# A change to a kernel

A Trainium2 kernel in raw Bass. Each change is traced through the code before it is run; then its result is given, and at the end why.

## The inputs

From the reference program:

~~~python
kernel_name = 'mk_adaln_ffn_d2_seqx_r8_b1fe20'
~~~

The reference program's inputs, by name, type and shape:

~~~text
x: float32 [8, 128, 512]
itok_B_3_7: int32 [8]
itok_B_1_7: int32 [8]
L0_cond_weight: float32 [8, 512, 512]
L0_ffn_weight: float32 [512, 512]
L0_ffn_bias: float32 [512]
L0_ffn_lora_A: float32 [3, 16, 512]
L0_ffn_lora_B: float32 [3, 512, 16]
L0_ffn_lora_start_indices: int32 [4]
L1_cond_weight: float32 [512, 512]
L1_cond_bias: float32 [512]
L1_cond_lora_a_weights: float32 [8, 16, 512]
L1_cond_lora_b_weights: float32 [8, 512, 16]
L1_cond_scaling_factors: float32 [8]
L1_ffn_W: float32 [512, 512]
L1_ffn_b: float32 [512]
L1_ffn_A: float32 [512, 32]
L1_ffn_Bmat: float32 [32, 512]
L1_ffn_LiMEs: float32 [8, 32]
~~~

## The kernel

This version passes the check below. Parts that the changes do not touch are left out, as marked.

~~~python
from contextlib import ExitStack
import concourse.bass as bass
from concourse import mybir
F32 = mybir.dt.float32
F32R = mybir.dt.float32r
I32 = mybir.dt.int32
ALU = mybir.AluOpType
ACT = mybir.ActivationFunctionType
AX = mybir.AxisListType
P = 128
EPS = 1e-6
GAMMA = 0.5
SOFT_TOPK_TEMP = 0.5
ALPHA = 16.0
NB, S, D = 8, 128, 512
C = D // P
NP = NB // 2
NL0, R0 = 3, 16
NL1, R1 = 8, 16
K0, K1 = NL0 * R0, NL1 * R1
R, NE = 32, 8
NS = R + 2 * NE
SCALING = ALPHA / R
EARLY = {"small": C * NS, "b1": C * K1, "b2c": C, "s": 1, "b3": 1}
AL = {"a_t": C * P, "l_t": NE}
MIDDLE = {"bias": D, "a0": C * K0, "b0": D, "b1c": C}
# ... lines 27 to 30 left out
    at = 0
# ... lines 32 to 35 left out
def build(nc, id0, ids, x, W0, W1, W23, early, al, middle, late, out):
    NW = W0.shape[0]
    ctx = ExitStack()
    with ctx:
        def sb(name, shape, dt=F32):
            return ctx.enter_context(nc.sbuf_tensor(name, shape, dt))
        def sem(name):
            return ctx.enter_context(nc.semaphore(name))
        RING = 3
        w_in = sb("w_in", [P, RING, C * D])
        w_hi = sb("w_hi", [P, 2, C, D], F32R)
        w_lo = sb("w_lo", [P, 2, C, D], F32R)
        w1_hi = sb("w1_hi", [P, C, D], F32R)
        w1_lo = sb("w1_lo", [P, C, D], F32R)
        m_hi = sb("m_hi", [P, C, D], F32R)
        m_lo = sb("m_lo", [P, C, D], F32R)
        x_in = sb("x_in", [P, NP, C, 2 * S])
        x_hi = sb("x_hi", [P, NP, C, 2 * S], F32R)
        x_lo = sb("x_lo", [P, NP, C, 2 * S], F32R)
        c0_row = sb("c0_row", [P, 2, D])
        c0_hi = sb("c0_hi", [P, 2, C, 2 * S], F32R)
        c0_lo = sb("c0_lo", [P, 2, C, 2 * S], F32R)
# ... lines 58 to 61 left out
        a0_t = sb("a0_t", [P, C, 2 * K0], F32R)
        b0_hi = sb("b0_hi", [2 * K0, D], F32R)
# ... lines 64 to 66 left out
        be_hi = sb("be_hi", [K1, D], F32R)
        be_lo = sb("be_lo", [K1, D], F32R)
        ae = sb("ae", [P, C, 2 * NS], F32R)
        bes = sb("bes", [K1, 2 * NS], F32R)
        bm_parts = sb("bm_parts", [P, D], F32R)
        l_diag = sb("l_diag", [NB * NE, NB, R])
        early_t = sb("early_t", [P, width(EARLY)])
        middle_t = sb("middle_t", [P, width(MIDDLE)])
# ... lines 75 to 83 stand in the diff
        group_f = sb("group_f", [P, 3])
        ids_f = sb("ids_f", [P, NB + NL0 + 1])
# ... lines 86 to 92 left out
        r2d = sb("r2d", [2, 2])
# ... lines 94 to 104 left out
        small = early_t[:, place(EARLY, "small")].rearrange("p (c n) -> p c n", n=NS)
        b1_t = early_t[:, place(EARLY, "b1")].rearrange("p (c k) -> p c k", k=K1)
        b2_c = early_t[:, place(EARLY, "b2c")]
        s_c = early_t[:, place(EARLY, "s")]
        b3_c = early_t[:, place(EARLY, "b3")]
        bias_all = middle_t[:, place(MIDDLE, "bias")]
        a0_f = middle_t[:, place(MIDDLE, "a0")].rearrange("p (c k) -> p c k", k=K0)
        b0_f = middle_t[0:2 * K0, place(MIDDLE, "b0")]
# ... lines 113 to 115 left out
        l_rep = late_t[0:NB * NE, place(LATE, "lr")]
        x3 = x_in[:, NP - 1].rearrange("p c s -> p (c s)")
        be_f, bes_f = x3[:, 0:D], x3[:, D:D + NS]
        ae_f = x3[:, D + NS:D + NS + C * NS].rearrange("p (c n) -> p c n", n=NS)
        x2 = x_in[:, NP - 2].rearrange("p c s -> p (c s)")
        al_t = x2[0:R, 0:width(AL)]
# ... lines 122 to 127 stand in the diff
        free = [w_in[:, n] for n in range(RING)]
        z_t = free[0][0:2 * NS, 0:NB * S]
        zr = free[0][:, NB * S:NB * (S + NS)].rearrange("p (b n) -> p b n", n=NS)
        zp = free[0][:, NB * (S + NS):NB * (S + NS + R)].rearrange("p (b r) -> p b r", r=R)
        w_tok = free[0][0:NB * NE, NB * (S + NS + R):NB * (S + NS + R) + S]
        zs = free[1][:, 0:NB * P].rearrange("p (b g r) -> p b g r", b=NB, g=4)
        z_parts = c0_hi[:, 0].rearrange("p c s -> p (c s)").rearrange("p (b s) -> p b s", b=NB)
# ... lines 135 to 146 stand in the diff
        a0_hi_done, a0_done = sem("a0_hi_done"), sem("a0_done")
        b0_hi_done, b0_done = sem("b0_hi_done"), sem("b0_done")
# ... lines 149 to 158 stand in the diff
        low0_ready, low0_hi_done, low0_lo_done = sem("low0_ready"), sem("low0_hi_done"), sem("low0_lo_done")
        low1_ready, low1_hi_done, low1_lo_done = sem("low1_ready"), sem("low1_hi_done"), sem("low1_lo_done")
        y_ready, x1_summed = sem("y_ready"), sem("x1_summed")
        x1_hi_done, x1_lo_done = sem("x1_hi_done"), sem("x1_lo_done")
        al_ready, small_done = sem("al_ready"), sem("small_done")
        small_hi_done, small_lo_done = sem("small_hi_done"), sem("small_lo_done")
        bias_ready, be_ready, smalls_ready = sem("bias_ready"), sem("be_ready"), sem("smalls_ready")
        bias_done, be_scaled, be_done, ae_saved = sem("bias_done"), sem("be_scaled"), sem("be_done"), sem("ae_saved")
        ae_ready, aet_ready, aet_saved = sem("ae_ready"), sem("aet_ready"), sem("aet_saved")
        ae_summed, ae_done, bsm_step = sem("ae_summed"), sem("ae_done"), sem("bsm_step")
        bes_saved, bes_summed, bes_done = sem("bes_saved"), sem("bes_summed"), sem("bes_done")
# ... lines 170 to 173 left out
        rb_ready, lg_step, sub_done, ex_done = sem("rb_ready"), sem("lg_step"), sem("sub_done"), sem("ex_done")
# ... lines 175 to 183 left out
        def columns(step):
            return slice(0, D) if step < NB - 1 else slice(D // 2 * (step - NB + 1), D // 2 * (step - NB + 2))
        def f32(ap):
            return ap.bitcast(F32)
        def w23_in(c, which):
            at = 2 * D * (c % 2) + D * which
            return w_in[:, c // 2, at:at + D]
# ... lines 191 to 262 stand in the diff
                sp.dma_start(out[b][:, at], out_sb[:, b % 4, at]).then_inc(out_stored[b % 4], 16)
            for n in range(4):
# ... lines 265 to 303 stand in the diff
                                    channel_multiplier=1).then_inc(ldiag_step, 1)
            pool.wait_ge(ldiag_step, 1)
# ... lines 306 to 337 stand in the diff
                nc.scalar.copy(m_hi[:, m], bank[m][:]).then_inc(m_hi_done, 1)
            def low0_high(i):
# ... lines 340 to 343 left out
                for j in range(2):
                    at = slice(S * j, S * (j + 1))
                    last = nc.scalar.activation(low0_hi[:, at], bank[6][0:2 * K0, at], ACT.Copy,
                                                scale=mask0[0:2 * K0, 2 * i + j:2 * i + j + 1])
                last.then_inc(low0_hi_done, 1)
            def low1_high(i):
                act.wait_ge(low1_ready, i + 1)
                for j in range(2):
                    b = 2 * i + j
                    last = nc.scalar.activation(low1_hi[:, b], bank[7][:, S * j:S * (j + 1)], ACT.Copy,
# ... lines 354 to 359 stand in the diff
                    act.wait_ge(c0t_ready, b - 1)
                act.wait_ge(c0_ready, b + 1)
                nc.scalar.copy(c0_row[:, b % 2], bank[b % 2][:]).then_inc(c0_saved, 1)
            def c0_high(b):
                if b >= 4:
                    act.wait_ge(y_ready, 2 * (b // 2 - 1))
                act.wait_ge(c0t_ready, b + 1)
                nc.scalar.copy(tok(c0_hi[:, (b // 2) % 2], b),
                               bank[2 + b % 2][:].rearrange("p (c s) -> p c s", s=S)).then_inc(c0t_hi_done, 1)
# ... lines 369 to 410 stand in the diff
            nc.scalar.copy(bes[:, 0:NS], bes_f).then_inc(bes_saved, 1)
            act.wait_ge(ae_summed, 1)
            nc.scalar.copy(ae[:, :, 0:NS], ae_f).then_inc(ae_saved, 1)
            nc.scalar.copy(bm_parts[:], bm4).then_inc(bm_hi_done, 1)
            for i in range(1, NP):
# ... lines 416 to 440 left out
            nc.scalar.activation(gate[:], gate[:], ACT.Exp, scale=-1.0 / SOFT_TOPK_TEMP).then_inc(gate_exp, 1)
            act.wait_ge(zp_hi_done, 1)
            hi2 = f32(zp_hi[:]).unsqueeze(2).to_broadcast([P, NB, 2, R])
            nc.scalar.copy(zs[:, :, 0:2, :], hi2).then_inc(zs_hi_done, 1)
            act.wait_ge(zst_ready, 1)
            nc.scalar.copy(z_parts[:, 0:4], bank[4][:].rearrange("p (b s) -> p b s", s=S)).then_inc(zst_saved, 1)
            act.wait_ge(zst_ready, 2)
# ... lines 448 to 461 stand in the diff
                dve.wait_ge(c0t_hi_done, b + 1)
                nc.vector.tensor_tensor(tok(c0_lo[:, (b // 2) % 2], b),
                                        bank[2 + b % 2][:].rearrange("p (c s) -> p c s", s=S),
                                        f32(tok(c0_hi[:, (b // 2) % 2], b)), ALU.subtract).then_inc(c0t_lo_done, 1)
            def low0_low(i):
# ... lines 467 to 469 left out
                for j in range(2):
                    at = slice(S * j, S * (j + 1))
                    last = nc.vector.scalar_tensor_tensor(low0_lo[:, at], bank[6][0:2 * K0, at],
                                                          mask0[0:2 * K0, 2 * i + j:2 * i + j + 1],
                                                          f32(low0_hi[:, at]), ALU.mult, ALU.subtract)
                last.then_inc(low0_lo_done, 1)
            def low1_low(i):
                dve.wait_ge(low1_hi_done, i + 1)
                for j in range(2):
                    b = 2 * i + j
                    last = nc.vector.scalar_tensor_tensor(low1_lo[:, b], bank[7][:, S * j:S * (j + 1)],
                                                          mask1[:, b:b + 1], f32(low1_hi[:, b]),
                                                          ALU.mult, ALU.subtract)
                last.then_inc(low1_lo_done, 1)
            def small_saved(i):
                dve.wait_ge(zt_ready, i + 1)
                nc.vector.tensor_scalar(z_t[:, 2 * S * i:2 * S * (i + 1)],
                                        bank[ZT_BANK[i]][0:2 * NS, 0:2 * S],
                                        bias_small[:, 0:1], None, ALU.add).then_inc(zt_saved, 1)
            def m_low(m):
# ... lines 490 to 500 stand in the diff
                    y = bank[4 + h][:, 2 * S * (m % 2):2 * S * (m % 2 + 1)]
                    last = nc.vector.scalar_tensor_tensor(x_in[:, i, m], y, bias1_c[:, m:m + 1], x_in[:, i, m],
                                                          ALU.add, ALU.add)
                last.then_inc(x1_summed, 1)
            steps = [0]
            def masks():
                def step(ins):
                    steps[0] += 1
                    ins.then_inc(mask_step, 1)
                dve.wait_ge(iota_done, 1)
                step(nc.vector.tensor_copy(part_f[:], iota_i[:, 0:1]))
                step(nc.vector.tensor_copy(batch_f[:], iota_i[:, 1:1 + NB]))
                dve.wait_ge(ids_landed, 16)
                step(nc.vector.tensor_copy(ids_f[:], ids_i[:]))
                step(nc.vector.tensor_scalar(iota_i[:, 0:1], iota_i[:, 0:1], 4, None, ALU.logical_shift_right))
                dve.wait_ge(mask_step, steps[0])
                step(nc.vector.tensor_copy(group_f[:, 0:1], iota_i[:, 0:1]))
                step(nc.vector.tensor_scalar(group_f[:, 1:2], part_f[:], float(K0), float(-NL0), ALU.is_ge, ALU.mult))
                starts_f = ids_f[:, NB:]
                step(nc.vector.tensor_tensor(started[:], starts_f.unsqueeze(1).to_broadcast([P, NB, NL0 + 1]),
                                             batch_f[:].unsqueeze(2).to_broadcast([P, NB, NL0 + 1]), ALU.is_le))
                dve.wait_ge(mask_step, steps[0])
                step(nc.vector.tensor_reduce(seg_f[:], started[:], AX.X, ALU.add))
                step(nc.vector.scalar_tensor_tensor(group_f[:, 2:3], group_f[:, 0:1], 2.0, group_f[:, 1:2],
                                                    ALU.add, ALU.add))
                dve.wait_ge(mask_step, steps[0])
                nc.vector.tensor_scalar(mask0[:], seg_f[:], group_f[:, 2:3], None, ALU.is_equal)
# ... lines 528 to 561 stand in the diff
            nc.vector.tensor_reduce(bias_small[:], bank[4][0:2 * NS, 2 * NS:2 * NS + 2], AX.X,
                                    ALU.add).then_inc(bsm_step, 1)
# ... lines 564 to 590 stand in the diff
                    dve.wait_ge(bm_hi_done, 1)
                    for a in (1, 3):
                        at = slice(R * a, R * (a + 1))
# ... lines 594 to 602 stand in the diff
                                            ALU.subtract).then_inc(bes_done, 1)
                    dve.wait_ge(ae_saved, 2)
# ... lines 605 to 611 stand in the diff
            low0_low(NP - 1)
            low1_low(NP - 2)
            x1_sum(NP - 1, 0)
            x1_sum(NP - 1, 1)
            def small_sum(h):
                dve.wait_ge(zr_ready, h + 1)
                ps = bank[ZR_BANK[h]][:, 0:4 * 2 * NS].rearrange("p (b n) -> p b n", n=2 * NS)
                nc.vector.tensor_copy(zr[:, 4 * h:4 * h + 4], ps[:, :, 0:NS]).then_inc(zr_step, 1)
# ... lines 620 to 626 stand in the diff
            small_saved(3)
            small_sum(1)
            dve.wait_ge(zr_done, 2)
            nc.vector.tensor_reduce(top[:], zr[:, :, R:NS].rearrange("p b (g e) -> p g b e", g=2), AX.XY, ALU.max,
# ... lines 631 to 639 left out
            nc.vector.tensor_scalar(r2d[:], ident[0:2, 0:2], r2[:, 0:1], GAMMA, ALU.mult, ALU.mult).then_inc(r_done, 1)
            dve.wait_ge(rb_ready, 1)
            nc.vector.tensor_copy(r_b[:], bank[4][:, S:S + 2]).then_inc(lg_step, 1)
            dve.wait_ge(lg_step, 1)
            nc.vector.tensor_scalar(lgd[:], zr[:, :, R + NE:NS], r_b[:, 1:2], None, ALU.mult).then_inc(lg_step, 1)
            dve.wait_ge(lg_step, 2)
            nc.vector.scalar_tensor_tensor(lg[:], zr[:, :, R:R + NE], r_b[:, 0:1], lgd[:], ALU.mult,
                                           ALU.add).then_inc(lg_step, 1)
# ... lines 648 to 701 left out
        def _(pe):
            mm = nc.tensor.matmul
            def product(o, parts, start=True, stop=True):
                for n, (st, mv) in enumerate(parts):
                    ins = mm(o, st, mv, start=start and n == 0, stop=stop and n == len(parts) - 1)
                return ins
            def three(hi, lo, mhi, mlo):
                return [(hi, mhi), (hi, mlo), (lo, mhi)]
            def wide(o, at, parts):
                for n, (st, mv) in enumerate(parts):
                    ins = mm(o[:, at:at + mv.shape[-1]], st, mv, start=n == 0, stop=n == len(parts) - 1)
                return ins
            def layer_a(b):
                i = b // 2
                if b >= 2:
                    pe.wait_ge(c0_saved, b - 1)
                else:
                    pe.wait_ge(m_lo_done, b + 1)
                pe.wait_ge(x_hi_done, i + 1)
# ... lines 721 to 727 stand in the diff
                    last = product(bank[b % 2][:], parts, start=h == 0, stop=h == 1)
                last.then_inc(c0_ready, 1)
            def turn_c0(b):
                pe.wait_ge(c0_saved, b + 1)
                if b >= 2:
                    pe.wait_ge(c0t_lo_done, b - 1)
                elif b == 1:
                    pe.wait_ge(m_lo_done, C)
                else:
                    pe.wait_ge(ae_summed, 1)
                for c in range(C):
                    last = nc.tensor.transpose(bank[2 + b % 2][:, S * c:S * (c + 1)], chunk(c0_row[:, b % 2], c),
                                               ident[:])
                last.then_inc(c0t_ready, 1)
            def low0(i):
# ... lines 743 to 748 left out
                parts = []
                for c in range(C):
                    parts += [(a0_t[:, c], c0_hi[:, i % 2, c]), (a0_t[:, c], c0_lo[:, i % 2, c])]
                product(bank[6][0:2 * K0, 0:2 * S], parts).then_inc(low0_ready, 1)
            def layer_b(i, h):
                if i >= 1:
# ... lines 755 to 762 stand in the diff
                else:
                    pe.wait_ge(ae_saved, 1)
                for m in (2 * h, 2 * h + 1):
                    o = bank[4 + h][:, 2 * S * (m % 2):2 * S * (m % 2 + 1)]
                    parts = []
# ... lines 768 to 772 left out
                    last = product(o, three(chunk(b0_hi[:], m), chunk(b0_lo[:], m), low0_hi[:], low0_lo[:]),
                                   start=False)
                last.then_inc(y_ready, 1)
            def low1(i):
                pe.wait_ge(x1_lo_done, 2 * i + 2)
                if i >= 1:
                    pe.wait_ge(low1_lo_done, i)
                else:
                    pe.wait_ge(a1_done, 1)
                    pe.wait_ge(be_scaled, 1)
                parts = []
                for c in range(C):
# ... lines 785 to 791 stand in the diff
                pe.wait_ge(w3_lo_done, c + 1)
                for m in range(C):
                    mm(bank[m][:], chunk(w_hi[:, 1, c], m), w1_lo[:, c], start=False, stop=False)
# ... lines 795 to 807 stand in the diff
            pe.wait_ge(small_lo_done, 1)
            parts = []
# ... lines 810 to 834 stand in the diff
                last = nc.tensor.transpose(bank[2][:, 2 * NS * c:2 * NS * (c + 1)], chunk(ae_rows, c),
# ... lines 836 to 845 stand in the diff
                layer_b(i - 1, 0)
                turn_c0(2 * i)
                layer_a(2 * i + 1)
                layer_b(i - 1, 1)
                turn_c0(2 * i + 1)
            def small_outputs(i):
                parts = []
# ... lines 853 to 856 left out
                product(bank[ZT_BANK[i]][0:2 * NS, 0:2 * S], parts).then_inc(zt_ready, 1)
            def turn_small(i):
# ... lines 859 to 863 left out
                if i % 2 == 1:
                    last.then_inc(zr_ready, 1)
# ... lines 866 to 886 left out
            pe.wait_ge(x1_summed, 2 * NP - 1)
            small_outputs(2)
            pe.wait_ge(low0_lo_done, NP)
            turn_small(0)
            turn_small(1)
            pe.wait_ge(be_done, 1)
# ... lines 893 to 895 left out
            pe.wait_ge(x1_summed, 2 * NP)
# ... lines 897 to 903 left out
            nc.tensor.transpose(bank[4][0:2, 0:S], top[:], ident[:]).then_inc(topt_ready, 1)
# ... lines 905 to 911 stand in the diff
            nc.tensor.transpose(bank[5][0:NB * NE, 0:S], wgt[:].rearrange("p b e -> p (b e)"),
                                ident[:]).then_inc(wt_ready, 1)
# ... lines 914 to 921 left out
            for b in range(NB):
                last = nc.tensor.transpose(bank[4 + b // 4][:, S * (b % 4):S * (b % 4 + 1)],
                                           zs[:, b].rearrange("p g r -> p (g r)"), ident[:])
                if b % 4 == 3:
                    last.then_inc(zst_ready, 1)
# ... lines 927 to 936 left out
ZR_BANK = [6, 2]
OUT_BANK = [0, 1, 3, 2, 7, 6, 0, 1, 3]
# ... lines 939 to 955 left out
    small = np.zeros((P, C, NS), np.float32)
# ... lines 957 to 961 left out
    ids = np.concatenate([v["itok_B_1_7"], v["L0_ffn_lora_start_indices"]]).astype(np.int32)
# ... lines 963 to 988 left out
~~~

## The check

Each version is built for the chip and then run in the instruction-level simulator with its race detector on. The run must end, and the outputs must be finite and agree with the reference within bounds. A version can fail by a data race, a semaphore race, a deadlock, NaN or inf, wrong values, a read of memory that it has not written, or a refusal by the build. The simulator fills memory that was never written with NaN and refuses most reads of bytes that still belong to an earlier tile.

## Change 1, to the kernel above

~~~diff
--- before.py
+++ after.py
@@ -75,9 +75,11 @@
         late_t = sb("late_t", [P, width(LATE)])
         bias_small = sb("bias_small", [2 * NS, 1])
         b2_parts = sb("b2_parts", [P, C, 2], F32R)
+        warm = sb("warm", [P, D], mybir.dt.bfloat16)
         ident = sb("ident", [P, P])
         ident_r = sb("ident_r", [P, P], F32R)
-        ones2 = sb("ones2", [2, P])
+        ones_f = sb("ones_f", [P, P])
+        ones_r = sb("ones_r", [P, P], F32R)
         ids_i = sb("ids_i", [P, NB + NL0 + 1], I32)
         iota_i = sb("iota_i", [P, 1 + NB], I32)
         part_f = sb("part_f", [P, 1])
@@ -122,6 +124,9 @@
         a_t = al_t[:, place(AL, "a_t")].rearrange("p (c k) -> p c k", k=P)
         l_t = al_t[:, place(AL, "l_t")]
         ae_rows = c0_row[0:2 * NS, 1]
+        bw = c0_row[:, 0]
+        bw_hi = c0_lo[:, 0, 0:2].rearrange("p c s -> p (c s)")
+        bw_lo = c0_lo[:, 0, 2:4].rearrange("p c s -> p (c s)")
         b1_hi = c0_hi[:, 1, 0:2].rearrange("p c s -> p (c s)").rearrange("p (c k) -> p c k", k=K1)
         b1_lo = c0_hi[:, 1, 2:4].rearrange("p c s -> p (c s)").rearrange("p (c k) -> p c k", k=K1)
         small_parts = c0_hi[:, 0, :, 0:2 * NS]
@@ -135,12 +140,16 @@
         out_sb = free[2].rearrange("p (n d) -> p n d", d=D)
         bank = [ctx.enter_context(nc.psum_tensor(f"bank{n}", [P, D], F32)) for n in range(8)]
         w23_landed = [sem(f"w23_landed{c}") for c in range(C)]
-        w_landed = [[sem(f"w_landed{n}_{h}") for h in range(2)] for n in range(RING)]
+        w2_0_landed = sem("w2_0_landed")
+        w_landed = [[sem(f"w_landed{b}_{h}") for h in range(2)] for b in range(NB)]
+        w1_landed = [sem(f"w1_landed{h}") for h in range(2)]
         x_landed = [sem(f"x_landed{i}") for i in range(NP)]
         early_landed, al_landed, ids_landed = sem("early_landed"), sem("al_landed"), sem("ids_landed")
         middle_landed, late_landed = sem("middle_landed"), sem("late_landed")
         out_stored = [sem(f"out_stored{n}") for n in range(4)]
         ident_zero, ident_done, iota_done = sem("ident_zero"), sem("ident_done"), sem("iota_done")
+        warm_done, ones_r_done = sem("warm_done"), sem("ones_r_done")
+        bw_step, bw_hi_done, bw_lo_done = sem("bw_step"), sem("bw_hi_done"), sem("bw_lo_done")
         ones_done, ldiag_step = sem("ones_done"), sem("ldiag_step")
         ident_r_done, bm_hi_done, bm_done = sem("ident_r_done"), sem("bm_hi_done"), sem("bm_done")
         mask_step, masks_done = sem("mask_step"), sem("masks_done")
@@ -149,10 +158,10 @@
         a1_hi_done, a1_done = sem("a1_hi_done"), sem("a1_done")
         b1_hi_done, b1_lo_done = sem("b1_hi_done"), sem("b1_lo_done")
         b2_hi_done, b2_lo_done = sem("b2_hi_done"), sem("b2_lo_done")
-        w2_hi_done, w2_lo_done = sem("w2_hi_done"), sem("w2_lo_done")
+        w2_hi0_done, w2_hi_done, w2_lo_done = sem("w2_hi0_done"), sem("w2_hi_done"), sem("w2_lo_done")
         w3_hi_done, w3_lo_done = sem("w3_hi_done"), sem("w3_lo_done")
-        w_hi_done, w_lo0_done, w_lo1_done = sem("w_hi_done"), sem("w_lo0_done"), sem("w_lo1_done")
-        w1_hi_done, w1_lo0_done, w1_lo1_done = sem("w1_hi_done"), sem("w1_lo0_done"), sem("w1_lo1_done")
+        w_hi_done, w_lo_done = sem("w_hi_done"), sem("w_lo_done")
+        w1_hi_done, w1_lo_done = sem("w1_hi_done"), sem("w1_lo_done")
         x_hi_done, x_lo_done = sem("x_hi_done"), sem("x_lo_done")
         c0_ready, c0_saved = sem("c0_ready"), sem("c0_saved")
         c0t_ready, c0t_hi_done, c0t_lo_done = sem("c0t_ready"), sem("c0t_hi_done"), sem("c0t_lo_done")
@@ -191,72 +200,41 @@
         order = [0, 1, "w1"] + list(range(2, NB))
         def w_slot(b):
             n = order.index(b)
-            return (n + 2) % RING, 16 * (n // RING + 1)
+            return (n + 2) % RING
         def raw(b, h):
             half = C * D // 2
-            return w_in[:, w_slot(b)[0], half * h:half * (h + 1)].rearrange("p (c d) -> p c d", d=D)
+            return w_in[:, w_slot(b), half * h:half * (h + 1)].rearrange("p (c d) -> p c d", d=D)
         def part(ap, h):
             return ap[:, 2 * h:2 * h + 2]
         block = ctx.enter_context(nc.Block())
         @block.sync
         def _(sp):
-            which = {}
-            def read_ids(batches):
-                for b in batches:
-                    which[b] = sp.value_load(id0[0:1, b:b + 1], min_val=0, max_val=NW - 1)
             def load_x(i):
                 sp.dma_start(x_in[:, i].rearrange("p c s -> p (c s)"), x[i]).then_inc(x_landed[i], 16)
-            def load_w(b):
-                slot = w_slot(b)[0]
-                n = order.index(b)
-                if n in (1, 2):
-                    sp.wait_ge(w2_lo_done, 2 * n)
-                    sp.wait_ge(w3_lo_done, 2 * n)
-                elif n >= 3 and order[n - 3] == "w1":
-                    sp.wait_ge(w1_hi_done, 2)
-                    sp.wait_ge(w1_lo0_done, 1)
-                    sp.wait_ge(w1_lo1_done, 1)
-                elif n >= 3:
-                    sp.wait_ge(w_hi_done, 2 * order[n - 3] + 2)
-                    sp.wait_ge(w_lo0_done, order[n - 3] + 1)
-                    sp.wait_ge(w_lo1_done, order[n - 3] + 1)
-                half = C * D // 2
-                for h in range(2):
-                    dst = w_in[:, slot, half * h:half * (h + 1)]
-                    if b == "w1":
-                        sp.dma_start(dst, W1[:, half * h:half * (h + 1)]).then_inc(w_landed[slot][h], 16)
-                    else:
-                        src = W0[bass.ds(which[b], 1), :, half * h:half * (h + 1)]
-                        sp.dma_start(dst.unsqueeze(1), src.rearrange("w p n -> p w n")).then_inc(w_landed[slot][h], 16)
             for c in range(C):
                 at = 2 * D * (c % 2)
-                sp.dma_start(w_in[:, c // 2, at:at + 2 * D], W23[c]).then_inc(w23_landed[c], 16)
-            sp.dma_start(al_t, al).then_inc(al_landed, 16)
-            sp.dma_start(early_t[:], early).then_inc(early_landed, 16)
-            sp.dma_start(ids_i[:], ids).then_inc(ids_landed, 16)
+                if c == 0:
+                    sp.dma_start(w_in[:, 0, D:2 * D], W23[0][:, D:2 * D]).then_inc(w23_landed[0], 16)
+                    sp.dma_start(w_in[:, 0, 0:D], W23[0][:, 0:D]).then_inc(w2_0_landed, 16)
+                else:
+                    sp.dma_start(w_in[:, c // 2, at:at + 2 * D], W23[c]).then_inc(w23_landed[c], 16)
             load_x(0)
-            read_ids((0, 1))
-            load_w(0)
-            load_w(1)
-            load_w("w1")
+            slot, half = w_slot("w1"), C * D // 2
+            sp.wait_ge(w2_lo_done, 4)
+            sp.wait_ge(w3_lo_done, 4)
+            sp.wait_ge(bw_step, 4)
+            for h in range(2):
+                sp.dma_start(w_in[:, slot, half * h:half * (h + 1)],
+                             W1[:, half * h:half * (h + 1)]).then_inc(w1_landed[h], 16)
             sp.dma_start(middle_t[:], middle).then_inc(middle_landed, 16)
             load_x(1)
-            read_ids((2, 3))
-            load_w(2)
             sp.dma_start(late_t[:], late).then_inc(late_landed, 16)
-            load_w(3)
-            read_ids((4, 5))
-            load_w(4)
             sp.wait_ge(al_ready, 1)
             load_x(2)
-            read_ids((6, 7))
-            load_w(5)
             sp.wait_ge(be_done, 1)
             sp.wait_ge(bes_done, 1)
             sp.wait_ge(ae_done, 1)
             load_x(3)
-            load_w(6)
-            load_w(7)
             for step in range(NB + 1):
                 b, at = min(step, NB - 1), columns(step)
                 sp.wait_ge(out_done, step + 1)
@@ -265,39 +243,38 @@
                 sp.wait_ge(out_stored[n], 32 if n < 3 else 48)
         @block.gpsimd
         def _(pool):
+            def load_w(b):
+                which = pool.value_load(id0[0:1, b:b + 1], min_val=0, max_val=NW - 1)
+                slot = w_slot(b)
+                n = order.index(b)
+                if n == 1:
+                    pool.wait_ge(w2_lo_done, 2)
+                    pool.wait_ge(w3_lo_done, 2)
+                    pool.wait_ge(bw_step, 2)
+                elif n >= 3 and order[n - 3] == "w1":
+                    pool.wait_ge(w1_hi_done, 2)
+                    pool.wait_ge(w1_lo_done, 2)
+                elif n >= 3:
+                    pool.wait_ge(w_hi_done, 2 * order[n - 3] + 2)
+                    pool.wait_ge(w_lo_done, 2 * order[n - 3] + 2)
+                half = C * D // 2
+                for h in range(2):
+                    dst = w_in[:, slot, half * h:half * (h + 1)]
+                    src = W0[bass.ds(which, 1), :, half * h:half * (h + 1)]
+                    pool.dma_start(dst.unsqueeze(1), src.rearrange("w p n -> p w n")).then_inc(w_landed[b][h], 16)
+            pool.dma_start(ids_i[:], ids).then_inc(ids_landed, 16)
+            pool.dma_start(al_t, al).then_inc(al_landed, 16)
+            pool.dma_start(early_t[:], early).then_inc(early_landed, 16)
+            nc.gpsimd.iota(iota_i[:, 0:1], [[0, 1]], base=0, channel_multiplier=1)
+            nc.gpsimd.iota(iota_i[:, 1:1 + NB], [[1, NB]], base=0, channel_multiplier=0).then_inc(iota_done, 1)
+            load_w(0)
             nc.gpsimd.memset(ident[:], 0.0).then_inc(ident_zero, 1)
             pool.wait_ge(ident_zero, 1)
             nc.gpsimd.affine_select(out=ident[:], in_=ident[:], compare_op=ALU.not_equal, fill=1.0, base=0,
                                     pattern=[[-1, P]], channel_multiplier=1).then_inc(ident_done, 1)
-            nc.gpsimd.memset(ones2[:], 1.0).then_inc(ones_done, 1)
-            nc.gpsimd.iota(iota_i[:, 0:1], [[0, 1]], base=0, channel_multiplier=1)
-            nc.gpsimd.iota(iota_i[:, 1:1 + NB], [[1, NB]], base=0, channel_multiplier=0).then_inc(iota_done, 1)
-            def x_low(i):
-                pool.wait_ge(x_hi_done, i + 1)
-                nc.gpsimd.tensor_tensor(x_lo[:, i], x_in[:, i], f32(x_hi[:, i]), ALU.subtract).then_inc(x_lo_done, 1)
-            def x1_low(i, h):
-                pool.wait_ge(x1_hi_done, 2 * i + h + 1)
-                nc.gpsimd.tensor_tensor(part(x_lo[:, i], h), part(x_in[:, i], h), f32(part(x_hi[:, i], h)),
-                                        ALU.subtract).then_inc(x1_lo_done, 1)
-            def w_low(b):
-                if b >= 2:
-                    pool.wait_ge(c0_ready, b - 1)
-                elif b == 1:
-                    pool.wait_ge(ae_ready, 1)
-                pool.wait_ge(w_hi_done, 2 * b + 2)
-                nc.gpsimd.tensor_tensor(part(w_lo[:, b % 2], 1), raw(b, 1), f32(part(w_hi[:, b % 2], 1)),
-                                        ALU.subtract).then_inc(w_lo1_done, 1)
-            x_low(0)
-            w_low(0)
-            w_low(1)
-            pool.wait_ge(bias_ready, 1)
-            pool.wait_ge(w1_hi_done, 2)
-            nc.gpsimd.tensor_tensor(part(w1_lo[:], 1), raw("w1", 1), f32(part(w1_hi[:], 1)),
-                                    ALU.subtract).then_inc(w1_lo1_done, 1)
-            x_low(1)
-            w_low(2)
-            pool.wait_ge(be_scaled, 2)
-            nc.gpsimd.tensor_tensor(be_lo[:], be_f, f32(be_hi[:]), ALU.subtract).then_inc(be_done, 1)
+            nc.gpsimd.memset(ones_f[:], 1.0).then_inc(ones_done, 1)
+            load_w(1)
+            load_w(2)
             pool.wait_ge(late_landed, 16)
             nc.gpsimd.affine_select(out=l_diag[:], in_=l_rep.unsqueeze(1).to_broadcast([NB * NE, NB, R]),
                                     compare_op=ALU.is_ge, fill=0.0, base=0, pattern=[[-NE, NB], [0, R]],
@@ -306,32 +283,25 @@
             nc.gpsimd.affine_select(out=l_diag[:], in_=l_diag[:], compare_op=ALU.is_ge, fill=0.0,
                                     base=NE - 1, pattern=[[NE, NB], [0, R]],
                                     channel_multiplier=-1).then_inc(ldiag_step, 1)
-            for i in range(1, NP):
-                w_low(2 * i + 1)
-                if i + 1 < NP:
-                    x_low(i + 1)
-                    w_low(2 * i + 2)
-                x1_low(i - 1, 0)
-                x1_low(i - 1, 1)
+            for b in range(3, NB):
+                load_w(b)
         @block.scalar
         def _(act):
             def x_high(i):
                 act.wait_ge(x_landed[i], 16)
                 nc.scalar.copy(x_hi[:, i], x_in[:, i]).then_inc(x_hi_done, 1)
             def w_high(b, half=range(2)):
-                slot, landed = w_slot(b)
                 for h in half:
                     if b >= 2 and h == 0:
                         act.wait_ge(c0_ready, b - 1)
                     elif b == 1 and h == 0:
                         act.wait_ge(ae_ready, 1)
-                    act.wait_ge(w_landed[slot][h], landed)
+                    act.wait_ge(w_landed[b][h], 16)
                     nc.scalar.copy(part(w_hi[:, b % 2], h), raw(b, h)).then_inc(w_hi_done, 1)
             def w1_high():
-                slot, landed = w_slot("w1")
-                act.wait_ge(bias_ready, 1)
+                act.wait_ge(be_ready, 1)
                 for h in range(2):
-                    act.wait_ge(w_landed[slot][h], landed)
+                    act.wait_ge(w1_landed[h], 16)
                     nc.scalar.copy(part(w1_hi[:], h), raw("w1", h)).then_inc(w1_hi_done, 1)
             def m_high(m):
                 act.wait_ge(m_ready, m + 1)
@@ -354,6 +324,8 @@
                                                 scale=mask1[:, b:b + 1])
                 last.then_inc(low1_hi_done, 1)
             def save_c0(b):
+                if b == 0:
+                    act.wait_ge(bw_lo_done, 1)
                 if b == 1:
                     act.wait_ge(aet_ready, 1)
                 if b >= 2:
@@ -369,42 +341,46 @@
             def x1_high(i, h):
                 act.wait_ge(x1_summed, 2 * i + h + 1)
                 nc.scalar.copy(part(x_hi[:, i], h), part(x_in[:, i], h)).then_inc(x1_hi_done, 1)
-            act.wait_ge(ident_done, 1)
-            nc.scalar.copy(ident_r[:], ident[:]).then_inc(ident_r_done, 1)
             for c in range(C):
                 act.wait_ge(w23_landed[c], 16)
                 nc.scalar.copy(w1_hi[:, c], w23_in(c, 1)).then_inc(w3_hi_done, 1)
-                nc.scalar.copy(w_hi[:, 1, c], w23_in(c, 0)).then_inc(w2_hi_done, 1)
-            act.wait_ge(early_landed, 16)
+                if c >= 1:
+                    nc.scalar.copy(w_hi[:, 1, c], w23_in(c, 0)).then_inc(w2_hi_done, 1)
+                if c == 1:
+                    act.wait_ge(early_landed, 16)
+                    act.wait_ge(al_ready, 1)
+                    nc.scalar.copy(small[:, :, R + NE:NS],
+                                   bank[4][:, 0:C * NE].rearrange("p (c e) -> p c e", e=NE)).then_inc(small_done, 1)
+                    act.wait_ge(small_done, 1)
+                    nc.scalar.copy(small_parts[:, :, 0:NS], small).then_inc(small_hi_done, 1)
             nc.scalar.copy(b1_hi, b1_t).then_inc(b1_hi_done, 1)
-            act.wait_ge(al_ready, 1)
-            nc.scalar.copy(small[:, :, R + NE:NS],
-                           bank[4][:, 0:C * NE].rearrange("p (c e) -> p c e", e=NE)).then_inc(small_done, 1)
-            act.wait_ge(small_done, 1)
-            nc.scalar.copy(small_parts[:, :, 0:NS], small).then_inc(small_hi_done, 1)
+            act.wait_ge(ident_done, 1)
+            nc.scalar.copy(ident_r[:], ident[:]).then_inc(ident_r_done, 1)
             x_high(0)
             w_high(0)
+            act.wait_ge(bw_step, 4)
+            nc.scalar.copy(bw_hi, bw).then_inc(bw_hi_done, 1)
             for m in range(C):
                 m_high(m)
             w_high(1)
             act.wait_ge(ae_ready, 1)
             nc.scalar.copy(ae_rows, bank[5][0:2 * NS, :]).then_inc(ae_saved, 1)
+            save_c0(0)
             act.wait_ge(be_ready, 1)
             nc.scalar.activation(be_f, bank[7][:], ACT.Copy, scale=s_c).then_inc(be_scaled, 1)
             act.wait_ge(be_scaled, 1)
             nc.scalar.copy(be_hi[:], be_f).then_inc(be_scaled, 1)
-            w1_high()
+            w_high(2)
+            save_c0(1)
+            c0_high(0)
             act.wait_ge(smalls_ready, 1)
             nc.scalar.activation(bes_f, bank[4][:, 0:NS], ACT.Copy, scale=s_c).then_inc(bes_saved, 1)
+            w1_high()
             x_high(1)
             act.wait_ge(middle_landed, 16)
             nc.scalar.copy(a0_t[:, :, 0:K0], a0_f).then_inc(a0_hi_done, 1)
-            save_c0(0)
+            c0_high(1)
             nc.scalar.copy(b0_hi[:], b0_f).then_inc(b0_hi_done, 1)
-            w_high(2)
-            save_c0(1)
-            c0_high(0)
-            c0_high(1)
             act.wait_ge(late_landed, 16)
             nc.scalar.copy(a1_hi[:], a1_f).then_inc(a1_hi_done, 1)
             act.wait_ge(bes_summed, 1)
@@ -448,14 +424,18 @@
             nc.scalar.copy(z_parts[:, 4:8], bank[5][:].rearrange("p (b s) -> p b s", s=S)).then_inc(zst_saved, 1)
         @block.vector
         def _(dve):
+            def x_low(i):
+                dve.wait_ge(x_hi_done, i + 1)
+                nc.vector.tensor_tensor(x_lo[:, i], x_in[:, i], f32(x_hi[:, i]), ALU.subtract).then_inc(x_lo_done, 1)
             def w_low(b):
                 if b >= 2:
                     dve.wait_ge(c0_ready, b - 1)
                 elif b == 1:
                     dve.wait_ge(ae_ready, 1)
-                dve.wait_ge(w_hi_done, 2 * b + 1)
-                nc.vector.tensor_tensor(part(w_lo[:, b % 2], 0), raw(b, 0), f32(part(w_hi[:, b % 2], 0)),
-                                        ALU.subtract).then_inc(w_lo0_done, 1)
+                for h in range(2):
+                    dve.wait_ge(w_hi_done, 2 * b + h + 1)
+                    nc.vector.tensor_tensor(part(w_lo[:, b % 2], h), raw(b, h), f32(part(w_hi[:, b % 2], h)),
+                                            ALU.subtract).then_inc(w_lo_done, 1)
             def c0_low(b):
                 if b >= 4:
                     dve.wait_ge(y_ready, 2 * (b // 2 - 1))
@@ -490,11 +470,10 @@
                 dve.wait_ge(m_hi_done, m + 1)
                 nc.vector.tensor_tensor(m_lo[:, m], bank[m][:], f32(m_hi[:, m]),
                                         ALU.subtract).then_inc(m_lo_done, 1)
-            def x1_low(i):
-                for h in range(2):
-                    dve.wait_ge(x1_hi_done, 2 * i + h + 1)
-                    nc.vector.tensor_tensor(part(x_lo[:, i], h), part(x_in[:, i], h), f32(part(x_hi[:, i], h)),
-                                            ALU.subtract).then_inc(x1_lo_done, 1)
+            def x1_low(i, h):
+                dve.wait_ge(x1_hi_done, 2 * i + h + 1)
+                nc.vector.tensor_tensor(part(x_lo[:, i], h), part(x_in[:, i], h), f32(part(x_hi[:, i], h)),
+                                        ALU.subtract).then_inc(x1_lo_done, 1)
             def x1_sum(i, h):
                 dve.wait_ge(y_ready, 2 * i + h + 1)
                 for m in (2 * h, 2 * h + 1):
@@ -528,34 +507,54 @@
                 nc.vector.tensor_scalar(mask1[:], ids_f[:, 0:NB], group_f[:, 0:1], None,
                                         ALU.is_equal).then_inc(masks_done, 1)
                 dve.wait_ge(masks_done, 1)
+            nc.vector.memset(warm[:], 0.0).then_inc(warm_done, 1)
+            masks()
             for c in range(C):
+                if c == 0:
+                    dve.wait_ge(w2_0_landed, 16)
+                    nc.vector.tensor_copy(w_hi[:, 1, 0], w23_in(0, 0)).then_inc(w2_hi0_done, 1)
                 dve.wait_ge(w3_hi_done, c + 1)
                 nc.vector.tensor_tensor(w1_lo[:, c], w23_in(c, 1), f32(w1_hi[:, c]),
                                         ALU.subtract).then_inc(w3_lo_done, 1)
-                dve.wait_ge(w2_hi_done, c + 1)
+                dve.wait_ge(w2_hi_done if c else w2_hi0_done, c or 1)
                 nc.vector.tensor_tensor(w_lo[:, 1, c], w23_in(c, 0), f32(w_hi[:, 1, c]),
                                         ALU.subtract).then_inc(w2_lo_done, 1)
-            dve.wait_ge(early_landed, 16)
+                dve.wait_ge(early_landed, 16)
+                if c == 0:
+                    nc.vector.tensor_scalar(bw, w23_in(c, 1), b2_c[:, c:c + 1], None, ALU.mult).then_inc(bw_step, 1)
+                else:
+                    dve.wait_ge(bw_step, c)
+                    nc.vector.scalar_tensor_tensor(bw, w23_in(c, 1), b2_c[:, c:c + 1], bw, ALU.mult,
+                                                   ALU.add).then_inc(bw_step, 1)
+                if c == 1:
+                    dve.wait_ge(small_hi_done, 1)
+                    nc.vector.tensor_tensor(small_parts[:, :, NS:2 * NS], small, f32(small_parts[:, :, 0:NS]),
+                                            ALU.subtract).then_inc(small_lo_done, 1)
             nc.vector.tensor_copy(b2_parts[:, :, 0], b2_c).then_inc(b2_hi_done, 1)
             dve.wait_ge(b2_hi_done, 1)
             nc.vector.tensor_tensor(b2_parts[:, :, 1], b2_c, f32(b2_parts[:, :, 0]),
                                     ALU.subtract).then_inc(b2_lo_done, 1)
             dve.wait_ge(b1_hi_done, 1)
             nc.vector.tensor_tensor(b1_lo, b1_t, f32(b1_hi), ALU.subtract).then_inc(b1_lo_done, 1)
-            dve.wait_ge(small_hi_done, 1)
-            nc.vector.tensor_tensor(small_parts[:, :, NS:2 * NS], small, f32(small_parts[:, :, 0:NS]),
-                                    ALU.subtract).then_inc(small_lo_done, 1)
-            masks()
+            dve.wait_ge(ones_done, 1)
+            nc.vector.tensor_copy(ones_r[:], ones_f[:]).then_inc(ones_r_done, 1)
+            x_low(0)
             w_low(0)
+            dve.wait_ge(bw_hi_done, 1)
+            nc.vector.tensor_tensor(bw_lo, bw, f32(bw_hi), ALU.subtract).then_inc(bw_lo_done, 1)
             for m in range(C):
                 m_low(m)
             w_low(1)
             dve.wait_ge(bias_ready, 1)
             dve.wait_ge(middle_landed, 16)
             nc.vector.tensor_tensor(bias_all, bank[6][:], bias_all, ALU.add).then_inc(bias_done, 1)
-            dve.wait_ge(w1_hi_done, 1)
-            nc.vector.tensor_tensor(part(w1_lo[:], 0), raw("w1", 0), f32(part(w1_hi[:], 0)),
-                                    ALU.subtract).then_inc(w1_lo0_done, 1)
+            dve.wait_ge(aet_ready, 1)
+            aet = bank[2][:, 0:2 * C * NS].rearrange("p (c n) -> p c n", n=2 * NS)
+            nc.vector.tensor_copy(ae_f, aet[:, :, 0:NS]).then_inc(aet_saved, 1)
+            dve.wait_ge(aet_saved, 1)
+            nc.vector.tensor_tensor(ae_f, aet[:, :, NS:], ae_f, ALU.add).then_inc(ae_summed, 1)
+            w_low(2)
+            c0_low(0)
             dve.wait_ge(bes_saved, 1)
             nc.vector.scalar_tensor_tensor(bes_f, bank[4][:, NS:2 * NS], s_c, bes_f, ALU.mult,
                                            ALU.add).then_inc(bes_summed, 1)
@@ -564,27 +563,25 @@
             dve.wait_ge(bsm_step, 1)
             nc.vector.tensor_tensor(bias_small[R:R + NE], bias_small[R:R + NE], b3_c[R:R + NE],
                                     ALU.add).then_inc(bsm_step, 1)
+            for h in range(2):
+                dve.wait_ge(w1_hi_done, h + 1)
+                nc.vector.tensor_tensor(part(w1_lo[:], h), raw("w1", h), f32(part(w1_hi[:], h)),
+                                        ALU.subtract).then_inc(w1_lo_done, 1)
+            x_low(1)
             dve.wait_ge(a0_hi_done, 1)
             nc.vector.tensor_tensor(a0_t[:, :, K0:2 * K0], a0_f, f32(a0_t[:, :, 0:K0]),
                                     ALU.subtract).then_inc(a0_done, 1)
-            dve.wait_ge(aet_ready, 1)
-            aet = bank[2][:, 0:2 * C * NS].rearrange("p (c n) -> p c n", n=2 * NS)
-            nc.vector.tensor_copy(ae_f, aet[:, :, 0:NS]).then_inc(aet_saved, 1)
-            dve.wait_ge(aet_saved, 1)
-            nc.vector.tensor_tensor(ae_f, aet[:, :, NS:], ae_f, ALU.add).then_inc(ae_summed, 1)
+            c0_low(1)
             dve.wait_ge(b0_hi_done, 1)
             nc.vector.tensor_tensor(b0_lo[:], b0_f, f32(b0_hi[:]), ALU.subtract).then_inc(b0_done, 1)
-            w_low(2)
-            c0_low(0)
-            c0_low(1)
             for i in range(1, NP):
-                if i >= 2:
-                    w_low(2 * i + 1)
+                w_low(2 * i + 1)
                 low0_low(i - 1)
                 if i == 1:
-                    w_low(2 * i + 1)
                     dve.wait_ge(a1_hi_done, 1)
                     nc.vector.tensor_tensor(a1_lo[:], a1_f, f32(a1_hi[:]), ALU.subtract).then_inc(a1_done, 1)
+                    dve.wait_ge(be_scaled, 2)
+                    nc.vector.tensor_tensor(be_lo[:], be_f, f32(be_hi[:]), ALU.subtract).then_inc(be_done, 1)
                 if i >= 2:
                     low1_low(i - 2)
                 if i == 2:
@@ -594,9 +591,9 @@
                         nc.vector.tensor_tensor(bm_parts[at], bm4[at], f32(bm_parts[at]),
                                                 ALU.subtract).then_inc(bm_done, 1)
                 x1_sum(i - 1, 0)
+                c0_low(2 * i)
                 if i + 1 < NP:
                     w_low(2 * i + 2)
-                c0_low(2 * i)
                 if i == 1:
                     dve.wait_ge(bes_saved, 2)
                     nc.vector.tensor_tensor(bes[:, NS:2 * NS], bes_f, f32(bes[:, 0:NS]),
@@ -605,7 +602,11 @@
                     nc.vector.tensor_tensor(ae[:, :, NS:2 * NS], ae_f, f32(ae[:, :, 0:NS]),
                                             ALU.subtract).then_inc(ae_done, 1)
                 x1_sum(i - 1, 1)
+                x1_low(i - 1, 0)
+                if i + 1 < NP:
+                    x_low(i + 1)
                 c0_low(2 * i + 1)
+                x1_low(i - 1, 1)
             dve.wait_ge(bsm_step, 2)
             small_saved(0)
             small_saved(1)
@@ -620,7 +621,8 @@
                 dve.wait_ge(zr_step, h + 1)
                 nc.vector.tensor_tensor(zr[:, 4 * h:4 * h + 4], ps[:, :, NS:2 * NS], zr[:, 4 * h:4 * h + 4],
                                         ALU.add).then_inc(zr_done, 1)
-            x1_low(NP - 1)
+            x1_low(NP - 1, 0)
+            x1_low(NP - 1, 1)
             small_saved(2)
             low1_low(NP - 1)
             small_sum(0)
@@ -721,7 +723,7 @@
                 pe.wait_ge(x_lo_done, i + 1)
                 for h in range(2):
                     pe.wait_ge(w_hi_done, 2 * b + h + 1)
-                    pe.wait_ge((w_lo0_done, w_lo1_done)[h], b + 1)
+                    pe.wait_ge(w_lo_done, 2 * b + h + 1)
                     parts = []
                     for c in (2 * h, 2 * h + 1):
                         parts += three(tok(x_hi[:, i, c], b), tok(x_lo[:, i, c], b), w_hi[:, b % 2, c], w_lo[:, b % 2, c])
@@ -755,8 +757,7 @@
                     pe.wait_ge(x1_summed, 2 * (i - 1) + h + 1)
                 elif h == 0:
                     pe.wait_ge(w1_hi_done, 2)
-                    pe.wait_ge(w1_lo0_done, 1)
-                    pe.wait_ge(w1_lo1_done, 1)
+                    pe.wait_ge(w1_lo_done, 2)
                     pe.wait_ge(bes_summed, 1)
                     pe.wait_ge(bsm_step, 1)
                     pe.wait_ge(b0_done, 1)
@@ -785,7 +786,7 @@
                     parts += three(a1_hi[:, c], a1_lo[:, c], x_hi[:, i, c], x_lo[:, i, c])
                 product(bank[7][:, 0:2 * S], parts).then_inc(low1_ready, 1)
             def m_chunk(c):
-                pe.wait_ge(w2_hi_done, c + 1)
+                pe.wait_ge(w2_hi_done if c else w2_hi0_done, c or 1)
                 pe.wait_ge(w3_hi_done, c + 1)
                 for m in range(C):
                     mm(bank[m][:], chunk(w_hi[:, 1, c], m), w1_hi[:, c], start=c == 0, stop=False)
@@ -795,13 +796,16 @@
                 pe.wait_ge(w2_lo_done, c + 1)
                 for m in range(C):
                     mm(bank[m][:], chunk(w_lo[:, 1, c], m), w1_hi[:, c], start=False, stop=False)
-            for c in range(C - 1):
+            pe.wait_ge(warm_done, 1)
+            for _ in range(8):
+                mm(bank[5][:], warm[:, 0:P], warm[:], start=True, stop=True)
+            for c in range(C):
                 m_chunk(c)
-            pe.wait_ge(al_landed, 16)
-            for c in range(C):
-                last = mm(bank[4][:, NE * c:NE * (c + 1)], a_t[:, c], l_t, start=True, stop=True)
-            last.then_inc(al_ready, 1)
-            m_chunk(C - 1)
+                if c == 0:
+                    pe.wait_ge(al_landed, 16)
+                    for k in range(C):
+                        last = mm(bank[4][:, NE * k:NE * (k + 1)], a_t[:, k], l_t, start=True, stop=True)
+                    last.then_inc(al_ready, 1)
             pe.wait_ge(ident_r_done, 1)
             for m in range(C):
                 mm(chunk(bank[m][:], m), ident_r[:], ident_r[:], start=False, stop=True).then_inc(m_ready, 1)
@@ -810,25 +814,15 @@
             for c in range(C):
                 parts += [(small_parts[:, c], w_hi[:, 1, c]), (small_parts[:, c], w_lo[:, 1, c])]
             product(bank[5][0:2 * NS, :], parts).then_inc(ae_ready, 1)
+            layer_a(0)
+            pe.wait_ge(bw_lo_done, 1)
+            pe.wait_ge(ones_r_done, 1)
+            product(bank[6][:], [(ones_r[:], bw_hi), (ones_r[:], bw_lo)]).then_inc(bias_ready, 1)
             pe.wait_ge(b1_lo_done, 1)
             parts = []
             for c in range(C):
                 parts += three(b1_hi[:, c], b1_lo[:, c], w1_hi[:, c], w1_lo[:, c])
             product(bank[7][:], parts).then_inc(be_ready, 1)
-            pe.wait_ge(b2_lo_done, 1)
-            parts = []
-            for c in range(C):
-                hi, lo = (b2_parts[:, c, k:k + 1].to_broadcast([P, P]) for k in (0, 1))
-                parts += three(hi, lo, w1_hi[:, c], w1_lo[:, c])
-            product(bank[6][:], parts).then_inc(bias_ready, 1)
-            pe.wait_ge(small_done, 1)
-            parts = []
-            for c in range(C):
-                parts += [(b1_hi[:, c], small_parts[:, c]), (b1_lo[:, c], small_parts[:, c, 0:NS])]
-            wide(bank[4], 0, parts)
-            product(bank[4][0:2 * NS, 2 * NS:2 * NS + 2],
-                    [(small_parts[:, c], b2_parts[:, c]) for c in range(C)]).then_inc(smalls_ready, 1)
-            layer_a(0)
             pe.wait_ge(ae_saved, 1)
             pe.wait_ge(m_lo_done, 3)
             for c in range(C):
@@ -836,10 +830,19 @@
                                            ident[0:2 * NS, 0:2 * NS])
             last.then_inc(aet_ready, 1)
             layer_a(1)
+            pe.wait_ge(small_done, 1)
+            pe.wait_ge(b2_lo_done, 1)
+            parts = []
+            for c in range(C):
+                parts += [(b1_hi[:, c], small_parts[:, c]), (b1_lo[:, c], small_parts[:, c, 0:NS])]
+            wide(bank[4], 0, parts)
+            product(bank[4][0:2 * NS, 2 * NS:2 * NS + 2],
+                    [(small_parts[:, c], b2_parts[:, c]) for c in range(C)]).then_inc(smalls_ready, 1)
             turn_c0(0)
-            turn_c0(1)
             for i in range(1, NP):
                 layer_a(2 * i)
+                if i == 1:
+                    turn_c0(1)
                 low0(i - 1)
                 if i >= 2:
                     low1(i - 2)
@@ -905,7 +908,7 @@
             second_layer(1, range(3, C))
             pe.wait_ge(r_done, 1)
             pe.wait_ge(ones_done, 1)
-            mm(bank[4][:, S:S + 2], ones2[:], r2d[:], start=True, stop=True).then_inc(rb_ready, 1)
+            mm(bank[4][:, S:S + 2], ones_f[0:2], r2d[:], start=True, stop=True).then_inc(rb_ready, 1)
             second_layer(2)
             second_layer(3)
             pe.wait_ge(wgt_done, 1)
~~~

### Trace

1. Hunks in order.
- Buffers: adds `warm`, `ones_f`, `ones_r`, drops `ones2`; aliases `bw` on `c0_row[:,0]`, `bw_hi`/`bw_lo` on `c0_lo[:,0]`.
- Semaphores: `w_landed` per batch and half, `w1_landed`, `w2_0_landed`, `w2_hi0_done`, the `bw_*` set; `w_lo_done` and `w1_lo_done` replace the split pairs.
- SP: W0 loads leave, W23[0] splits. Pool: takes ids, al, early and W0 loads, loses all subtractions.
- ACT: small and `c0` work reordered, `w1_high` waits `be_ready`.
- DVE: takes every low part, `be_lo`, the `bw` sum; masks move first.
- PE: eight warm matmuls on bank 5, al product after chunk 0, bias by `ones_r` on bank 6, smalls and `turn_c0(1)` later; `ones_f[0:2]` replaces `ones2`.

2. Space and operands. Growth is 1024 + 512 + 512 - 512 = 1536 bytes per partition; the full total has declarations left out. The new semaphores number a few dozen at most. `bw_hi` is 2 x 256 = 512 columns of F32R, equal to D. `ones_f[0:2]` is [2,128] against `r2d` [2,2], both fp32 at partition 0. Warm operands are bf16 in SBUF, M=128 and N=512. All legal.

3. Slots of `w_in`. W23 chunks 0,1 sit in slot 0 and 2,3 in slot 1. `(n + 2) % RING` gives b0 slot 2, b1 slot 0, w1 slot 1, b2 slot 2, b3 slot 0, b4 slot 1, b5 slot 2, b6 slot 0, b7 slot 1. b0 waits for nothing and slot 2 is empty. b1 waits w2_lo 2, w3_lo 2, bw_step 2, which covers both readers of chunks 0,1 plus the new `bw` reader. w1 waits for 4, 4, 4. b2 waits w_hi 2, w_lo 2; b3 waits 4 and 4; b4 waits w1_hi 2, w1_lo 2; b5 waits 6 and 6. The replacement counts match two increments per batch, on both engines. No early overwrite.

4. Landing counts. Could one DMA's increments fill another's wait? Each `w_landed[b][h]` has exactly one DMA and a wait of 16, so no sharing remains. Chunk 0's W2 half has its own `w2_0_landed`, and only DVE reads that half.

5. Counts for W2 high. ACT increments `w2_hi_done` for c=1,2,3, giving 1,2,3. DVE and PE wait `w2_hi_done if c else w2_hi0_done, c or 1`: c=0 waits 1 on the new semaphore, c=1 waits 1, c=3 waits 3. These agree.

6. Start-up cycle. DVE at c=1 waits `small_hi_done`; ACT at c=1 waits `al_ready`; PE raises that after `m_chunk(0)`, which needs w3_hi 1, w3_lo 1, w2_hi0 1, w2_lo 1. Those come from c=0 work preceding both waits. `al_landed` comes from Pool's queue before any Pool wait. No cycle.

7. The `bw` arithmetic. c=0 writes `w23_in(0,1) * b2_c[:,0]`; c=1..3 add after `bw_step` c. Summing over partitions with ones gives the sum over c and p of b2 times W3, the former bias product. `early_landed` is waited before the first read. The high and low split keeps the precision. Values agree.

8. The `bw` aliases. `save_c0(0)` overwrites `c0_row[:,0]` after `bw_lo_done` 1; ACT's own read for `bw_hi` is earlier and `bw_lo_done` follows `bw_hi_done`. `c0_low(0)` overwrites `bw_hi`/`bw_lo` after c0t_hi 1, hence after `turn_c0(0)`, which PE runs after the bias product; the Trainium skill (TensorE page) says matmuls complete in program order. The same chain covers `small_parts`, read by the moved smalls before `turn_c0(0)`. Closed.

9. `w1_high` now waits `be_ready`. Is W3 in `w1_hi` still read afterwards? Its readers are the m chunks, the be product, and DVE's W3 low parts. The be product is the last PE reader, and PE had w3_lo 4. The bias product no longer reads it. `w1_lo` is rewritten after `w1_hi_done`, also past `be_ready`.

10. Banks. Bank 5: warm, then ae, same engine with `start=True`. Bank 4: al read by ACT ends in `small_done`, waited before smalls. Bank 7: unchanged, `low1` waits be_scaled. Bank 2: `turn_c0(0)` waits ae_summed. Bank 3: `turn_c0(1)` waits m_lo 4. Bank 0: `layer_a(0)` waits m_lo 1. `low0`'s waits on bank 6 are left out and untouched.

11. Middle ordering. PE runs layer_a(0), bias, be, aet, layer_a(1), smalls, turn_c0(0), layer_a(2), turn_c0(1). ACT's w_high(1) needs ae_ready; ae_saved follows; save_c0(0) needs bw_lo, which DVE does before m_low. DVE waits bias_ready, then aet_ready; both precede anything needing its later work. DVE's w_low(2) needs w_hi 6, which ACT reaches after be_ready. c0_high(0) needs ae_summed through PE; DVE did that before w_low(2). layer_a(2) needs x_lo 2: DVE's x_low(1) follows w1_hi 2 and x_hi 2, which ACT issues before c0_high(1). No cycle.

12. Loop i=1. DVE: w_low(3), low0_low(0), a1_lo, be_lo, x1_sum(0,0), c0_low(2), w_low(4), the bes and ae low parts (after bes_saved 2 and ae_saved 2), x1_sum(0,1), x1_low(0,0), x_low(2), c0_low(3), x1_low(0,1). w_low(3) needs w_hi 8; Pool's load 3 needs w_hi 4, w_lo 4 and `late_landed`, free of this loop. layer_a(4) needs x_lo 3, now behind x1_low(0,0). Would ACT put save_c0(4) before x1_high(0,0)? ACT's loop order is left out, so this stays unproved; i=3 skips x_low and needs w_low(7) first, which waits for c0_ready 6 and then for w_hi 15 and 16.

13. Tail and SP. load_x(3) waits be_done, bes_done, ae_done, all on DVE in i=1, and nothing earlier needs x 3. x1_low(3,0) and (3,1) keep the count at 8. `z_t` in slot 0 is written on DVE after its reads of b6, and ACT's high copies precede those.

14. Weighing. The riskiest new access is `bw_hi`/`bw_lo` inside `c0_lo`, closed by `turn_c0(0)` following the bias product and c0_low waiting c0t_hi. The residual doubts are the unprinted ACT loop order and the unformed space total. The forecast is that the version passes.

Verdict before the run: it passes the check (chance of passing: 80 in 100).

### Result

The version passed the check.

## Why change 1 passed

A near version failed with a semaphore race:

~~~text
SemaphoreRace: DVE (I-535) waits for semaphore $149 w2_hi_done >= 1, which can be met by DVE (I-531) (incremented it to 1) and also by Activation (I-314) (incremented it to 2): on hardware the wait may pass after either.
~~~

From that version to this one (the hunks that bear on the fault; 10 others are left out):

~~~diff
--- before.py
+++ after.py
@@ -158,5 +159,5 @@
         b1_hi_done, b1_lo_done = sem("b1_hi_done"), sem("b1_lo_done")
         b2_hi_done, b2_lo_done = sem("b2_hi_done"), sem("b2_lo_done")
-        w2_hi_done, w2_lo_done = sem("w2_hi_done"), sem("w2_lo_done")
+        w2_hi0_done, w2_hi_done, w2_lo_done = sem("w2_hi0_done"), sem("w2_hi_done"), sem("w2_lo_done")
         w3_hi_done, w3_lo_done = sem("w3_hi_done"), sem("w3_lo_done")
         w_hi_done, w_lo_done = sem("w_hi_done"), sem("w_lo_done")
@@ -514,9 +513,9 @@
                 if c == 0:
                     dve.wait_ge(w2_0_landed, 16)
-                    nc.vector.tensor_copy(w_hi[:, 1, 0], w23_in(0, 0)).then_inc(w2_hi_done, 1)
+                    nc.vector.tensor_copy(w_hi[:, 1, 0], w23_in(0, 0)).then_inc(w2_hi0_done, 1)
                 dve.wait_ge(w3_hi_done, c + 1)
                 nc.vector.tensor_tensor(w1_lo[:, c], w23_in(c, 1), f32(w1_hi[:, c]),
                                         ALU.subtract).then_inc(w3_lo_done, 1)
-                dve.wait_ge(w2_hi_done, c + 1)
+                dve.wait_ge(w2_hi_done if c else w2_hi0_done, c or 1)
                 nc.vector.tensor_tensor(w_lo[:, 1, c], w23_in(c, 0), f32(w_hi[:, 1, c]),
                                         ALU.subtract).then_inc(w2_lo_done, 1)
@@ -788,5 +787,5 @@
                 product(bank[7][:, 0:2 * S], parts).then_inc(low1_ready, 1)
             def m_chunk(c):
-                pe.wait_ge(w2_hi_done, c + 1)
+                pe.wait_ge(w2_hi_done if c else w2_hi0_done, c or 1)
                 pe.wait_ge(w3_hi_done, c + 1)
                 for m in range(C):
~~~

The easiest place to break was the split of the W2 high copies between two engines. In the passing version DVE copies chunk 0 with `.then_inc(w2_hi0_done, 1)`, while ACT alone raises `w2_hi_done` to 1, 2 and 3 for chunks 1 to 3. Both waiters choose by chunk: `w2_hi_done if c else w2_hi0_done, c or 1`, on DVE before the chunk's low part and on PE in `m_chunk`.

The near version let DVE's chunk 0 copy increment `w2_hi_done` as well. Its message names DVE's wait for `w2_hi_done >= 1`, which DVE I-531 or Activation I-314 could meet. These are likely the chunk 0 `tensor_copy` and ACT's chunk 1 copy. Passing on ACT's increment says nothing about `w_hi[:, 1, 0]`. The deciding rule, which fits the message, is that an increment which could meet the wait in place of one it counts must be ordered after the wait or after the increments it counts; ACT's was ordered after neither.

The reordered start also holds. `layer_a(2)` now precedes `turn_c0(1)` and needs x_hi and x_lo at 2. ACT issues `x_high(1)` before `c0_high(1)`, and DVE issues `x_low(1)` before `c0_low(1)`, so neither waits on the turn first.

The `bw` aliases hold: `save_c0(0)` waits for `bw_lo_done`, and `c0_low(0)` runs only after `turn_c0(0)`, which follows the bias product on PE.

On a chip. No chip run of this version is shown, and a pass in the simulator leaves that open.

The trace in hindsight. Step 5 decided the case: ACT gives `w2_hi_done` 1, 2, 3, and chunk 0 has its own semaphore. It compared counts but did not state the danger of two engines raising one semaphore with no order between their increments, which the near run shows. Step 11 closed the other main risk, with `x_high(1)` and `x_low(1)` ahead of the work that waits on `turn_c0(1)`. Step 10 left bank 6's `low0` waits, and step 12 left ACT's loop order, to lines not printed; step 2 could not form the space total. The pass settles those for the build and the simulator only.

To carry over. When part of a loop's copies moves to another engine, check that each increment a wait does not count is ordered after the wait or after the increments it counts, and where it is not, give the moved copy its own semaphore on the producer and on every waiter.
